# Gated cross-attention followed by a top-4 routed mixture-of-experts feed-forward layer

A Trainium2 kernel in raw Bass, and a series of changes to it. Each change is traced through the code, then its result is given.

Five engine programs run side by side and are ordered only by counting semaphores. `attend` normalises each 128-token tile, attends to the context and adds the gated result to `xs`; `route` normalises again, takes four experts per token and ranks each token within its expert, from counts that the Pool's `add_up` keeps. `attend` and `route` run as software pipelines through `pipeline`, which has an unrolled prologue, a register loop and an unrolled tail. The Vector and Tensor engines then give each choice a slot in expert-sorted tiles. The Pool gathers rows into `xg`, the turns of four tiles compute the expert layers and store to `y_rows`, and the Pool gathers results into `yg` for the Vector engine to add to `xs`.

## The inputs

The reference program's inputs, by name, type and shape:

~~~text
x: float32 [8, 256, 256]
ctx_1024: float32 [8, 120, 256]
g_xattn: float32 [1]
g_ffn: float32 [1]
L0_xattn_W: float32 [256, 256]
L0_xattn_b: float32 [256]
L0_ffn_expert_sel: float32 [64, 256]
L0_ffn_keys: float32 [64, 256, 128]
L0_ffn_values: float32 [64, 128, 256]
~~~

## The kernel

This version passes the check below.

~~~python
from contextlib import ExitStack
import concourse.bass as bass
from concourse import mybir
from concourse.bass import ds
F32 = mybir.dt.float32
BF16 = mybir.dt.bfloat16
F16 = mybir.dt.float16
I32 = mybir.dt.int32
U32 = mybir.dt.uint32
ALU = mybir.AluOpType
ACT = mybir.ActivationFunctionType
AX = mybir.AxisListType
P = 128
EPS = 1e-5
class At:
    def __init__(self, offset, register=None, step=0):
        self.offset, self.register, self.step = offset, register, step
    def __add__(self, n):
        return At(self.offset + n, self.register, self.step)
    def __sub__(self, n):
        return self + -n
    @property
    def value(self):
        return self.offset if self.register is None else self.register * self.step + self.offset
    def div(self, n):
        return At(self.offset // n, self.register, self.step // n)
    def mod(self, n):
        return self.offset % n
def row(ap, at):
    return ap[:, ds(at.value, 1), :].rearrange("p a n -> p (a n)")
def after(engine, semaphore, count, each=1):
    if count.register is None and count.offset <= 0:
        return
    engine.wait_ge(semaphore, count.value * each)
def flamingo_block(nc, x, ctx, g_xattn, g_ffn, w_q, b_q, expert_sel, keys, values, out):
    B, S, D = x.shape
    M = ctx.shape[1]
    E = expert_sel.shape[0]
    F = keys.shape[2]
    K = 4
    N = B * S
    C = D // P
    T = N // P
    TB = S // P
    U = 4
    LEAD = 3
    NT = -(-(E + (N * K - E) // P) // U) * U
    TURNS = NT // U
    NX = NT + LEAD
    HALF = B // 2 * M
    XCH = 4
    assert (D, M <= P, F, C, TB, E <= P, NT <= P) == (2 * P, True, P, 2, 2, True, True)
    x_tiles = x.rearrange("b (s p) d -> p (b s) d", p=P)
    out_tiles = out.rearrange("b (s p) d -> p (b s) d", p=P)
    xn_rows = nc.dram_tensor("xn_rows", [N, D], F32).ap()
    xn_tiles = xn_rows.rearrange("(t p) d -> p t d", p=P)
    y_rows = nc.dram_tensor("y_rows", [NT * P, D], F32).ap()
    y_tiles = y_rows.rearrange("(t p) d -> p t d", p=P)
    with ExitStack() as stack:
        def sb(name, shape, dt=F32):
            return stack.enter_context(nc.sbuf_tensor(name, shape, dt))
        def sem(name):
            return stack.enter_context(nc.semaphore(name))
        bank = stack.enter_context(nc.psum_tensor("bank", [P, 8, 512], F32))
        keys_sb = sb("keys_sb", [P, E * C, F])
        values_sb = sb("values_sb", [P, E, D])
        xs = sb("xs", [P, T, D])
        ctx_sb = sb("ctx_sb", [M, B, D])
        early_a = sb("early_a", [P, C * B * M])
        early_b = sb("early_b", [P, C * B * M])
        ctxT = early_a[:].rearrange("p (c m) -> p c m", c=C)
        wq_sb = sb("wq_sb", [P, C, D])
        bq_rows = sb("bq_rows", [C, P])
        bq_sb = sb("bq_sb", [P, C])
        m_sb = early_b[:].rearrange("p (c m) -> p c m", m=M)
        bias_row = sb("bias_row", [1, B, M])
        sel_sb = sb("sel_sb", [E, D])
        selT = sb("selT", [P, C, E])
        xn = sb("xn", [P, 4, D])
        xnT = sb("xnT", [P, 2, D])
        probs = sb("probs", [P, 2, M])
        probsT = sb("probsT", [M, 2, P])
        stats = sb("stats", [P, T, 2, 3])
        moments = sb("moments", [P, 4, T])
        mean = sb("mean", [P, T])
        var = sb("var", [P, T])
        std = sb("std", [P, T])
        rstd = sb("rstd", [P, T])
        neg_max = sb("neg_max", [P, T])
        row_sum = sb("row_sum", [P, T])
        inv_sum = sb("inv_sum", [P, T])
        gates_in = sb("gates_in", [P, 2])
        gate_tanh = sb("gate_tanh", [P, 2])
        ident = sb("ident", [P, P])
        ones_row = sb("ones_row", [1, P])
        ones_bf = sb("ones_bf", [P, P], BF16)
        before = sb("before", [P, P], BF16)
        upto = sb("upto", [P, P], BF16)
        iota_f = sb("iota_f", [P, P])
        iota_h = sb("iota_h", [P, P], F16)
        token_no = sb("token_no", [P, T])
        probs_sel = sb("probs_sel", [P, 2, E])
        top = sb("top", [P, 4, 8])
        top_at = sb("top_at", [P, 4, 8], U32)
        chosen = sb("chosen", [P, T * K, E], BF16)
        cum = sb("cum", [P, 2, K * E], BF16)
        rank = sb("rank", [P, T, E])
        picked = early_a[:, 0:4 * K * E].rearrange("p (k e) -> p k e", e=E)
        gate = sb("gate", [P, T * K])
        pos_f = sb("pos_f", [P, T * K])
        pos_i = sb("pos_i", [P, T * K], I32)
        part_i = sb("part_i", [P, 2, T * K], I32)
        lane_f = sb("lane_f", [P, T * K])
        tile_f = sb("tile_f", [P, T * K])
        base_sb = sb("base_sb", [P, E])
        count_i = sb("count_i", [E, 2], I32)
        tiles_bf = sb("tiles_bf", [E, P], BF16)
        end_f = sb("end_f", [E, 1])
        done_bf = sb("done_bf", [E, P], BF16)
        expert_of = sb("expert_of", [1, NT + 2 * U], I32)
        total_i = sb("total_i", [1, 1], I32)
        HOT = 4
        lane_hot = sb("lane_hot", [P, HOT, P], F16)
        tile_hot = sb("tile_hot", [P, HOT, P], F16)
        empty_f = sb("empty_f", [P, P])
        slot_token = sb("slot_token", [P, NX + 1], U32)
        xg, xgT = xn, xnT
        y_sb = early_b[:, 0:U * D].rearrange("p (u d) -> p u d", u=U)
        YG = 4
        yg = early_a[:, 0:YG * D].rearrange("p (u d) -> p u d", u=YG)
        hid = early_a[:, YG * D:YG * D + 2 * F].rearrange("p (u d) -> p u d", u=2)
        hidT = early_a[:, YG * D + 2 * F:YG * D + 2 * F + 2 * P].rearrange("p (u d) -> p u d", u=2)
        def pT(i): return bank[:, i, 0:D]
        def pS(i): return bank[:, 2 + i, 0:M]
        def pPT(i): return bank[0:M, 4 + i, 0:P]
        def pO(i): return bank[:, 6 + i, 0:D]
        def pL(i): return bank[:, 2 + i, 0:E]
        def pR(i): return bank[:, 4 + i, 0:E]
        def pH(i): return bank[:, 2 + i, 0:F]
        def pHT(i): return bank[:, 4 + i, 0:P]
        count_ps = bank[0:E, 6, 0:1]
        base_ps = bank[:, 6, 64:64 + E]
        end_ps = bank[0:E, 6, 192:193]
        expert_ps = bank[0:1, 6, 256:256 + P]
        total_ps = bank[0:1, 6, 448:449]
        slot_ps = bank[:, 7, 0:P]
        x_in = [sem(f"x_in{i}") for i in range(XCH)]
        ctx_in, wq_in, bq_in, sel_in, g_in = (sem(f"{n}_in") for n in ("ctx", "wq", "bq", "sel", "g"))
        weights_in = sem("weights_in")
        ident_ok, consts_ok, pool_own = sem("ident_ok"), sem("consts_ok"), sem("pool_own")
        tanh_ok, ctx_scaled = sem("tanh_ok"), sem("ctx_scaled")
        setup_t, setup_t_copied = sem("setup_t"), sem("setup_t_copied")
        setup_m, setup_m_copied = sem("setup_m"), sem("setup_m_copied")
        a_stats, m_own, var_ok, std_ok, rstd_ok = (
            sem(n) for n in ("a_stats", "m_own", "var_ok", "std_ok", "rstd_ok"))
        a_xn, a_T, a_Tc, a_S, a_max, a_exp, a_PT, a_PTc, a_O, a_inv, a_x2 = (
            sem(f"a_{n}") for n in ("xn", "T", "Tc", "S", "max", "exp", "PT", "PTc", "O", "inv", "x2"))
        b_stats, b_xn, b_T, b_Tc, b_L, b_sel, b_top, b_kept, b_at, b_hot, b_cum, b_R, b_rank = (
            sem(f"b_{n}") for n in ("stats", "xn", "T", "Tc", "L", "sel", "top", "kept", "at", "hot", "cum",
                                    "R", "rank"))
        xn_out = [sem(f"xn_out{i}") for i in range(4)]
        r_count, r_own, r_tiles, r_base, r_end, r_done, r_expert, r_experts_ok = (
            sem(f"r_{n}") for n in ("count", "own", "tiles", "base", "end", "done", "expert", "experts_ok"))
        r_hot, r_used, r_slots, r_pos_ok, r_slot_ok = (
            sem(f"r_{n}") for n in ("hot", "used", "slots", "pos_ok", "slot_ok"))
        xg_in = [sem(f"xg_in{i}") for i in range(U)]
        e_T, e_Tc, e_H, e_h, e_HT, e_hT, e_Y, e_y = (
            sem(f"e_{n}") for n in ("T", "Tc", "H", "h", "HT", "hT", "Y", "y"))
        y_out = [sem(f"y_out{i}") for i in range(U)]
        yg_in = [sem(f"yg_in{i}") for i in range(YG)]
        yg_used, out_done = sem("yg_used"), sem("out_done")
        block = stack.enter_context(nc.Block())
        def pipeline(eng, step, last, unroll):
            first = -(-(last + 2) // unroll) * unroll
            for s in range(first):
                step(At(s), s)
            with eng.Fori(first // unroll, T // unroll) as i:
                for u in range(unroll):
                    step(At(u, i, unroll), None)
            for s in range(T, T + last):
                step(At(s), s)
        def all_turns(eng, turn):
            turn(At(0))
            with eng.Fori(1, TURNS) as i:
                turn(At(0, i, U))
        def live(at, s, behind):
            return s is None or 0 <= s - behind < T
        @block.sync
        def _(sp):
            per = T // XCH
            sp.dma_start(xs[:, 0:per, :], x_tiles[:, 0:per, :]).then_inc(x_in[0], 16)
            sp.dma_start(ctx_sb[:], ctx.rearrange("b m d -> m b d")).then_inc(ctx_in, 16)
            sp.dma_start(wq_sb[:], w_q.rearrange("(c p) q -> p c q", p=P)).then_inc(wq_in, 16)
            for n in range(1, XCH):
                sp.dma_start(xs[:, n * per:(n + 1) * per, :],
                             x_tiles[:, n * per:(n + 1) * per, :]).then_inc(x_in[n], 16)
            k_src = keys.rearrange("e (c p) f -> p (e c) f", p=P)
            v_src = values.rearrange("e f d -> f e d")
            for n in range(0, E, 8):
                sp.dma_start(keys_sb[:, n * C:(n + 8) * C, :],
                             k_src[:, n * C:(n + 8) * C, :]).then_inc(weights_in, 16)
                sp.dma_start(values_sb[:, n:n + 8, :], v_src[:, n:n + 8, :]).then_inc(weights_in, 16)
            def store_xn(t):
                after(sp, b_xn, t + 1)
                sp.dma_start(xn_tiles[:, ds(t.value, 1), :], xn[:, t.mod(4):t.mod(4) + 1, :]
                             ).then_inc(xn_out[t.mod(4)], 16)
            with sp.Fori(0, T // 4) as i:
                for u in range(4):
                    store_xn(At(u, i, 4))
            sp.wait_ge(r_experts_ok, 2)
            with sp.Fori(0, TURNS) as i:
                for u in range(U):
                    t = At(u, i, U)
                    after(sp, e_y, t + 1)
                    sp.dma_start(y_tiles[:, ds(t.value, 1), :], y_sb[:, u:u + 1, :]
                                 ).then_inc(y_out[u], 16)
            with sp.Fori(0, T) as i:
                t = At(0, i, 1)
                after(sp, yg_used, t + 1, K)
                sp.dma_start(out_tiles[:, ds(t.value, 1), :], xs[:, ds(t.value, 1), :]
                             ).then_inc(out_done, 16)
            sp.wait_ge(out_done, 16 * T)
        @block.gpsimd
        def _(pool):
            pool.memset(ident[:], 0.0).then_inc(pool_own, 1)
            pool.wait_ge(pool_own, 1)
            pool.affine_select(out=ident[:], in_=ident[:], compare_op=ALU.not_equal, fill=1.0, base=0,
                               pattern=[[-1, P]], channel_multiplier=1).then_inc(ident_ok, 1)
            pool.memset(ones_row[:], 1.0).then_inc(consts_ok, 1)
            pool.memset(ones_bf[:], 1.0).then_inc(consts_ok, 1)
            pool.wait_ge(consts_ok, 2)
            pool.affine_select(out=before[:], in_=ones_bf[:], compare_op=ALU.is_gt, fill=0.0, base=0,
                               pattern=[[1, P]], channel_multiplier=-1).then_inc(consts_ok, 1)
            pool.affine_select(out=upto[:], in_=ones_bf[:], compare_op=ALU.is_ge, fill=0.0, base=0,
                               pattern=[[1, P]], channel_multiplier=-1).then_inc(consts_ok, 1)
            pool.iota(iota_f[:], pattern=[[1, P]], base=0, channel_multiplier=0,
                      allow_small_or_imprecise_dtypes=True).then_inc(consts_ok, 1)
            pool.iota(iota_h[:], pattern=[[1, P]], base=0, channel_multiplier=0,
                      allow_small_or_imprecise_dtypes=True).then_inc(consts_ok, 1)
            pool.iota(token_no[:], pattern=[[P, T]], base=1, channel_multiplier=1,
                      allow_small_or_imprecise_dtypes=True).then_inc(consts_ok, 1)
            pool.memset(cum[:, 0, :], 0.0).then_inc(consts_ok, 1)
            def add_up(t):
                after(pool, b_top, t + 1)
                pool.tensor_copy(gate[:, ds(t.value * K, K)], top[:, t.mod(4), 0:K]).then_inc(b_kept, 1)
                after(pool, b_hot, t + 1)
                after(pool, b_R, t)
                after(pool, b_cum, t)
                pool.tensor_tensor(
                    cum[:, (t.offset + 1) % 2, :], cum[:, t.mod(2), :],
                    chosen[:, ds(t.value * K, K), :].rearrange("p k e -> p (k e)"),
                    ALU.add).then_inc(b_cum, 1)
            pool.wait_ge(consts_ok, 8)
            for u in range(4):
                add_up(At(u))
            with pool.Fori(1, T // 4) as i:
                for u in range(4):
                    add_up(At(u, i, 4))
            pool.wait_ge(r_slot_ok, 2)
            for n in range(4):
                pool.wait_ge(xn_out[n], 16 * T // 4)
            for t in range(NX):
                if t >= U:
                    pool.wait_ge(e_T, t - U + 1)
                pool.indirect_dma_start(
                    xg[:, t % U, :], None, xn_rows, bass.IndirectOffsetOnAxis(ap=slot_token[:, t:t + 1], axis=0),
                    bounds_check=N - 1, oob_is_err=False).then_inc(xg_in[t % U], 16)
            for n in range(U):
                pool.wait_ge(y_out[n], 16 * TURNS)
            for n in range(T * K):
                if n >= YG:
                    pool.wait_ge(yg_used, n - YG + 1)
                pool.indirect_dma_start(
                    yg[:, n % YG, :], None, y_rows, bass.IndirectOffsetOnAxis(ap=pos_i[:, n:n + 1].bitcast(U32), axis=0),
                    bounds_check=NT * P - 1, oob_is_err=False).then_inc(yg_in[n % YG], 16)
        @block.tensor
        def _(pe):
            pe.wait_ge(ident_ok, 1)
            pe.wait_ge(ctx_in, 16)
            for n in range(B // 2):
                for b in (2 * n, 2 * n + 1):
                    for c in range(C):
                        at = ((b % 2) * C + c) * M
                        mm = pe.transpose(bank[:, 2 + n, at:at + M], ctx_sb[:, b, c * P:(c + 1) * P],
                                          ident[0:M, 0:M])
                mm.then_inc(setup_t, 1)
            pe.wait_ge(sel_in, 16)
            for c in range(C):
                mm = pe.transpose(bank[:, 6, c * E:(c + 1) * E], sel_sb[:, c * P:(c + 1) * P],
                                  ident[0:E, 0:E])
            mm.then_inc(setup_t, 1)
            pe.wait_ge(bq_in, 16)
            pe.transpose(bank[:, 7, 0:C], bq_rows[:], ident[0:C, 0:C]).then_inc(setup_t, 1)
            pe.wait_ge(wq_in, 16)
            pe.wait_ge(setup_t_copied, 6)
            banks = [2, 3, 4, 5]
            for n, (cq, half) in enumerate((cq, half) for cq in range(C) for half in range(2)):
                for c in range(C):
                    mm = pe.matmul(bank[:, banks[n], 0:HALF], wq_sb[:, c, cq * P:(cq + 1) * P],
                                   ctxT[:, c, half * HALF:(half + 1) * HALF], start=c == 0, stop=c == C - 1)
                mm.then_inc(setup_m, 1)
            for half in range(2):
                for c in range(C):
                    mm = pe.matmul(bank[0:1, 6 + half, 0:HALF], bq_sb[:, c:c + 1],
                                   ctxT[:, c, half * HALF:(half + 1) * HALF], start=c == 0, stop=c == C - 1)
                mm.then_inc(setup_m, 1)
            pe.wait_ge(setup_m_copied, 6)
            pe.wait_ge(consts_ok, 8)
            def attend(at, s):
                if live(at, s, 0):
                    t = at
                    after(pe, a_xn, t + 1)
                    after(pe, a_Tc, t - 1)
                    for c in range(C):
                        mm = pe.transpose(pT(t.mod(2))[:, c * P:(c + 1) * P],
                                          xn[:, t.mod(2), c * P:(c + 1) * P], ident[:])
                    mm.then_inc(a_T, 1)
                if live(at, s, 1):
                    t = at - 1
                    after(pe, a_Tc, t + 1)
                    after(pe, a_exp, t - 1)
                    for c in range(C):
                        pe.matmul(pS(t.mod(2)), xnT[:, t.mod(2), c * P:(c + 1) * P],
                                  row(m_sb, t.div(TB) + c * B), start=c == 0, stop=False)
                    pe.matmul(pS(t.mod(2)), ones_row[:], row(bias_row, t.div(TB)),
                              start=False, stop=True).then_inc(a_S, 1)
                if live(at, s, 2):
                    t = at - 2
                    after(pe, a_exp, t + 1)
                    after(pe, a_PTc, t - 1)
                    pe.transpose(pPT(t.mod(2)), probs[:, t.mod(2), :], ident[:]).then_inc(a_PT, 1)
                if live(at, s, 3):
                    t = at - 3
                    after(pe, a_PTc, t + 1)
                    after(pe, a_x2, t - 1)
                    pe.matmul(pO(t.mod(2)), probsT[:, t.mod(2), :], row(ctx_sb, t.div(TB)),
                              start=True, stop=True).then_inc(a_O, 1)
            pe.wait_ge(ctx_scaled, 1)
            pipeline(pe, attend, 3, 2)
            def route(at, s):
                if live(at, s, 0):
                    t = at
                    after(pe, b_xn, t + 1)
                    after(pe, b_Tc, t - 1)
                    for c in range(C):
                        mm = pe.transpose(pT(t.mod(2))[:, c * P:(c + 1) * P],
                                          xn[:, t.mod(4), c * P:(c + 1) * P], ident[:])
                    mm.then_inc(b_T, 1)
                if live(at, s, 1):
                    t = at - 1
                    after(pe, b_Tc, t + 1)
                    after(pe, b_sel, t - 1)
                    for c in range(C):
                        mm = pe.matmul(pL(t.mod(2)), xnT[:, t.mod(2), c * P:(c + 1) * P],
                                       selT[:, c, :], start=c == 0, stop=c == C - 1)
                    mm.then_inc(b_L, 1)
                if live(at, s, 4):
                    t = at - 4
                    after(pe, b_hot, t + 1)
                    after(pe, b_cum, t)
                    after(pe, b_rank, t - 1)
                    for k in range(K):
                        pe.matmul(pR(t.mod(2)), before[:], row(chosen, At(t.offset * K + k, t.register, t.step * K)),
                                  start=k == 0, stop=False)
                    for k in range(K):
                        mm = pe.matmul(pR(t.mod(2)), ones_bf[:], cum[:, t.mod(2), k * E:(k + 1) * E],
                                       start=False, stop=k == K - 1)
                    mm.then_inc(b_R, 1)
            pipeline(pe, route, 4, 4)
            pe.wait_ge(b_cum, T)
            for k in range(K):
                mm = pe.matmul(count_ps, cum[:, T % 2, k * E:(k + 1) * E], ones_bf[:, 0:1],
                               start=k == 0, stop=k == K - 1)
            mm.then_inc(r_count, 1)
            pe.wait_ge(r_tiles, 1)
            pe.matmul(base_ps, tiles_bf[:], before[0:E, 0:E], start=True, stop=True).then_inc(r_base, 1)
            pe.matmul(end_ps, upto[0:E, 0:E], tiles_bf[:, 0:1], start=True, stop=True).then_inc(r_end, 1)
            pe.matmul(total_ps, ones_bf[0:E, 0:1], tiles_bf[:, 0:1], start=True, stop=True).then_inc(r_end, 1)
            pe.wait_ge(r_done, 1)
            pe.matmul(expert_ps, ones_bf[0:E, 0:1], done_bf[:], start=True, stop=True).then_inc(r_expert, 1)
            def place(n, u):
                after(pe, r_hot, n + 1, 2)
                first = n.register is None and n.offset == 0
                pe.matmul(slot_ps, lane_hot[:, u, :], tile_hot[:, u, :], start=first, stop=False,
                          skip_group_check=True).then_inc(r_used, 1)
            for u in range(HOT):
                place(At(u), u)
            with pe.Fori(1, T * K // HOT) as i:
                for u in range(HOT):
                    place(At(u, i, HOT), u)
            pe.wait_ge(weights_in, 16 * 2 * E // 8)
            pe.wait_ge(r_experts_ok, 2)
            pe.wait_ge(r_slot_ok, 2)
            def transpose_rows(t):
                after(pe, xg_in[t.mod(U)], t.div(U) + 1, 16)
                after(pe, e_Tc, t - 1)
                for c in range(C):
                    mm = pe.transpose(pT(t.mod(2))[:, c * P:(c + 1) * P], xg[:, t.mod(U), c * P:(c + 1) * P], ident[:])
                mm.then_inc(e_T, 1)
            def hidden(t, expert):
                after(pe, e_Tc, t + 1)
                after(pe, e_h, t - 1)
                for c in range(C):
                    mm = pe.matmul(pH(t.mod(2)), xgT[:, t.mod(2), c * P:(c + 1) * P],
                                   keys_sb[:, ds(expert * C + c, 1), :].rearrange("p a n -> p (a n)"),
                                   start=c == 0, stop=c == C - 1)
                mm.then_inc(e_H, 1)
            def transpose_hidden(t):
                after(pe, e_h, t + 1)
                after(pe, e_hT, t - 1)
                pe.transpose(pHT(t.mod(2)), hid[:, t.mod(2), :], ident[:]).then_inc(e_HT, 1)
            def result(t, expert):
                after(pe, e_hT, t + 1)
                after(pe, e_y, t - 1)
                pe.matmul(pO(t.mod(2)), hidT[:, t.mod(2), :],
                          values_sb[:, ds(expert, 1), :].rearrange("p a n -> p (a n)"),
                          start=True, stop=True).then_inc(e_Y, 1)
            def experts(at, n):
                return nc.values_load_multi_w_load_instructions(
                    expert_of[0:1, ds(at.value, n)], engines=[mybir.EngineType.PE], min_val=0, max_val=E - 1,
                    skip_runtime_bounds_check_because="they are clamped where they are made")[1]
            first = experts(At(0), 4)
            transpose_rows(At(0))
            transpose_rows(At(1))
            hidden(At(0), first[0])
            transpose_rows(At(2))
            hidden(At(1), first[1])
            transpose_hidden(At(0))
            def turn(t):
                ex = experts(t, 2 * U)
                for u in range(U):
                    transpose_rows(t + u + 3)
                    hidden(t + u + 2, ex[u + 2])
                    transpose_hidden(t + u + 1)
                    result(t + u, ex[u])
            all_turns(pe, turn)
        @block.scalar
        def _(act):
            act.dma_start(sel_sb[:], expert_sel).then_inc(sel_in, 16)
            act.dma_start(bq_rows[:], b_q.rearrange("(c p) -> c p", p=P)).then_inc(bq_in, 16)
            act.dma_start(gates_in[:, 0:1], g_xattn.rearrange("(a b) -> a b", a=1).broadcast_to([P, 1])).then_inc(g_in, 16)
            act.dma_start(gates_in[:, 1:2], g_ffn.rearrange("(a b) -> a b", a=1).broadcast_to([P, 1])).then_inc(g_in, 16)
            act.wait_ge(g_in, 32)
            act.activation(gate_tanh[:], gates_in[:], ACT.Tanh).then_inc(tanh_ok, 1)
            for n in range(B // 2):
                act.wait_ge(setup_t, n + 1)
                act.copy(ctxT[:, :, 2 * n * M:2 * (n + 1) * M].rearrange("p c (b m) -> p b c m", b=2),
                         bank[:, 2 + n, 0:2 * C * M].rearrange("p (b c m) -> p b c m", b=2, c=C)
                         ).then_inc(setup_t_copied, 1)
            act.wait_ge(setup_t, 5)
            act.copy(selT[:].rearrange("p c e -> p (c e)"), bank[:, 6, 0:C * E]).then_inc(setup_t_copied, 1)
            act.wait_ge(setup_t, 6)
            act.copy(bq_sb[:], bank[:, 7, 0:C]).then_inc(setup_t_copied, 1)
            for n in range(4):
                act.wait_ge(setup_m, n + 1)
                act.copy(m_sb[:, n * B // 2:(n + 1) * B // 2, :].rearrange("p b m -> p (b m)"),
                         bank[:, 2 + n, 0:HALF]).then_inc(setup_m_copied, 1)
            for half in range(2):
                act.wait_ge(setup_m, 5 + half)
                act.copy(bias_row[:, half * B // 2:(half + 1) * B // 2, :].rearrange("p b m -> p (b m)"),
                         bank[0:1, 6 + half, 0:HALF]).then_inc(setup_m_copied, 1)
            act.wait_ge(var_ok, 1)
            act.activation(std[:], var[:], ACT.Sqrt, bias=0.0).then_inc(std_ok, 1)
            def attend(at, s):
                if live(at, s, 0):
                    t = at
                    after(act, a_T, t + 1)
                    after(act, a_S, t - 1)
                    act.copy(xnT[:, t.mod(2), :], pT(t.mod(2))).then_inc(a_Tc, 1)
                if live(at, s, 1):
                    t = at - 1
                    after(act, a_max, t + 1)
                    after(act, a_PT, t - 1)
                    act.activation(probs[:, t.mod(2), :], pS(t.mod(2)), ACT.Exp, bias=neg_max[:, ds(t.value, 1)],
                                   accum_out=row_sum[:, ds(t.value, 1)]).then_inc(a_exp, 1)
                if live(at, s, 2):
                    t = at - 2
                    after(act, a_PT, t + 1)
                    after(act, a_O, t - 1)
                    act.copy(probsT[:, t.mod(2), :], pPT(t.mod(2))).then_inc(a_PTc, 1)
            pipeline(act, attend, 2, 2)
            act.wait_ge(var_ok, 2)
            act.activation(std[:], var[:], ACT.Sqrt, bias=0.0).then_inc(std_ok, 1)
            def route(at, s):
                if live(at, s, 0):
                    t = at
                    after(act, b_T, t + 1)
                    after(act, b_L, t - 1)
                    act.copy(xnT[:, t.mod(2), :], pT(t.mod(2))).then_inc(b_Tc, 1)
                if live(at, s, 1):
                    t = at - 1
                    after(act, b_L, t + 1)
                    after(act, b_at, t - 1)
                    act.activation(probs_sel[:, t.mod(2), :], pL(t.mod(2)), ACT.Sigmoid).then_inc(b_sel, 1)
                if live(at, s, 4):
                    t = at - 4
                    after(act, b_R, t + 1)
                    act.copy(row(rank, t), pR(t.mod(2))).then_inc(b_rank, 1)
            pipeline(act, route, 4, 4)
            def rows_out(t):
                after(act, e_T, t + 1)
                after(act, e_H, t - 1)
                act.copy(xgT[:, t.mod(2), :], pT(t.mod(2))).then_inc(e_Tc, 1)
            for n in range(LEAD):
                rows_out(At(n))
            def turn(t):
                for u in range(U):
                    rows_out(t + u + 3)
                    after(act, e_Y, t + u + 1)
                    after(act, y_out[u], t.div(U), 16)
                    act.copy(y_sb[:, u, :], pO(u % 2)).then_inc(e_y, 1)
            all_turns(act, turn)
        @block.vector
        def _(dve):
            per = T // XCH
            def count_up(semaphore):
                counted = [0]
                def own(*instructions):
                    for ins in instructions:
                        ins.then_inc(semaphore, 1)
                    counted[0] += len(instructions)
                    dve.wait_ge(semaphore, counted[0])
                return own
            m_step = count_up(m_own)
            def mean_and_variance():
                even, odd = stats[:, :, 0, :], stats[:, :, 1, :]
                m_step(dve.tensor_tensor(moments[:, 0, :], even[:, :, 1], odd[:, :, 1], ALU.subtract),
                       dve.tensor_tensor(moments[:, 1, :], even[:, :, 2], odd[:, :, 2], ALU.add),
                       dve.tensor_tensor(moments[:, 2, :], even[:, :, 1], odd[:, :, 1], ALU.add))
                m_step(dve.tensor_tensor(moments[:, 3, :], moments[:, 0, :], moments[:, 0, :], ALU.mult),
                       dve.tensor_scalar(moments[:, 1, :], moments[:, 1, :], 1.0 / D, EPS, ALU.mult, ALU.add),
                       dve.tensor_scalar(mean[:], moments[:, 2, :], 0.5, None, ALU.mult))
                dve.scalar_tensor_tensor(out=var[:], in0=moments[:, 3, :], scalar=0.25, in1=moments[:, 1, :],
                                         op0=ALU.mult, op1=ALU.add).then_inc(var_ok, 1)
            for t in range(T):
                if t % per == 0:
                    dve.wait_ge(x_in[t // per], 16)
                dve.bn_stats(stats[:, t, :, :].rearrange("p a b -> p (a b)"), xs[:, t, :]).then_inc(a_stats, 1)
            dve.wait_ge(a_stats, T)
            mean_and_variance()
            dve.wait_ge(tanh_ok, 1)
            dve.wait_ge(setup_t, 4)
            dve.tensor_scalar(ctx_sb[:], ctx_sb[:], gate_tanh[0:M, 0:1], None, ALU.mult).then_inc(ctx_scaled, 1)
            dve.wait_ge(std_ok, 1)
            dve.reciprocal(rstd[:], std[:]).then_inc(rstd_ok, 1)
            dve.wait_ge(rstd_ok, 1)
            def attend(at, s):
                if live(at, s, 0):
                    t = at
                    after(dve, a_T, t - 1)
                    dve.tensor_scalar(xn[:, t.mod(2), :], row(xs, t), mean[:, ds(t.value, 1)],
                                      rstd[:, ds(t.value, 1)], ALU.subtract, ALU.mult).then_inc(a_xn, 1)
                if live(at, s, 2):
                    t = at - 2
                    after(dve, a_S, t + 1)
                    dve.tensor_reduce(neg_max[:, ds(t.value, 1)], pS(t.mod(2)), AX.X, ALU.max,
                                      negate=True).then_inc(a_max, 1)
                if live(at, s, 3):
                    t = at - 3
                    after(dve, a_exp, t + 1)
                    dve.reciprocal(inv_sum[:, ds(t.value, 1)], row_sum[:, ds(t.value, 1)]).then_inc(a_inv, 1)
                if live(at, s, 4):
                    t = at - 4
                    after(dve, a_O, t + 1)
                    after(dve, a_inv, t + 1)
                    dve.scalar_tensor_tensor(out=row(xs, t), in0=pO(t.mod(2)), scalar=inv_sum[:, ds(t.value, 1)],
                                             in1=row(xs, t), op0=ALU.mult, op1=ALU.add).then_inc(a_x2, 1)
                if live(at, s, 5):
                    t = at - 5
                    after(dve, a_x2, t + 1)
                    dve.bn_stats(stats[:, ds(t.value, 1), :, :].rearrange("p t a b -> p (t a b)"),
                                 row(xs, t)).then_inc(b_stats, 1)
            pipeline(dve, attend, 5, 2)
            dve.wait_ge(b_stats, T)
            dve.wait_ge(a_xn, T)
            mean_and_variance()
            dve.wait_ge(std_ok, 2)
            dve.reciprocal(rstd[:], std[:]).then_inc(rstd_ok, 1)
            dve.wait_ge(rstd_ok, 2)
            dve.wait_ge(a_T, T)
            dve.wait_ge(consts_ok, 8)
            def route(at, s):
                if live(at, s, 3):
                    after(dve, b_kept, at - 3 - 3)
                    after(dve, b_sel, at - 3 + 1)
                if live(at, s, 0):
                    t = at
                    after(dve, b_T, t - 3)
                    after(dve, xn_out[t.mod(4)], t.div(4), 16)
                    dve.tensor_scalar(xn[:, t.mod(4), :], row(xs, t), mean[:, ds(t.value, 1)],
                                      rstd[:, ds(t.value, 1)], ALU.subtract, ALU.mult).then_inc(b_xn, 1)
                if live(at, s, 3):
                    t = at - 3
                    dve.max(top[:, t.mod(4), :], probs_sel[:, t.mod(2), :]).then_inc(b_top, 1)
                    after(dve, b_top, t + 1)
                if live(at, s, 4):
                    t = at - 4
                    after(dve, b_at, t + 1)
                    dve.tensor_tensor(
                        chosen[:, ds(t.value * K, K), :],
                        iota_f[:, 0:E].rearrange("p (a e) -> p a e", a=1).broadcast_to([P, K, E]),
                        top_at[:, t.mod(4), 0:K].rearrange("p (k a) -> p k a", a=1).broadcast_to([P, K, E]),
                        ALU.is_equal).then_inc(b_hot, 1)
                if live(at, s, 3):
                    t = at - 3
                    dve.max_index(top_at[:, t.mod(4), :], top[:, t.mod(4), :],
                                  probs_sel[:, t.mod(2), :]).then_inc(b_at, 1)
            pipeline(dve, route, 4, 4)
            own = count_up(r_own)
            dve.wait_ge(r_count, 1)
            own(dve.tensor_scalar(count_i[:, 0:1], count_ps, float(P - 1), None, ALU.add))
            own(dve.tensor_scalar(count_i[:, 1:2], count_i[:, 0:1], P.bit_length() - 1, None,
                                  ALU.logical_shift_right))
            dve.tensor_copy(tiles_bf[:], count_i[:, 1:2].broadcast_to([E, P])).then_inc(r_tiles, 1)
            dve.wait_ge(r_end, 2)
            own(dve.tensor_scalar(base_sb[:], base_ps, float(P), None, ALU.mult))
            dve.tensor_copy(total_i[:], total_ps).then_inc(r_experts_ok, 1)
            own(dve.tensor_copy(end_f[:], end_ps))
            dve.tensor_scalar(done_bf[:], iota_f[0:E, :], end_f[:, 0:1], None, ALU.is_ge).then_inc(r_done, 1)
            dve.wait_ge(b_rank, T)
            own(dve.tensor_tensor(rank[:], rank[:],
                                  base_sb[:].rearrange("p (a e) -> p a e", a=1).broadcast_to([P, T, E]), ALU.add))
            for n in range(T // 4):
                own(dve.tensor_tensor(
                    picked.rearrange("p (t k) e -> p t k e", k=K),
                    chosen[:, n * 4 * K:(n + 1) * 4 * K, :].rearrange("p (t k) e -> p t k e", k=K),
                    rank[:, n * 4:(n + 1) * 4, :].rearrange("p t (a e) -> p t a e", a=1).broadcast_to([P, 4, K, E]),
                    ALU.mult))
                own(dve.tensor_reduce(pos_f[:, n * 4 * K:(n + 1) * 4 * K], picked, AX.X, ALU.add))
            dve.tensor_copy(pos_i[:], pos_f[:]).then_inc(r_pos_ok, 1)
            dve.wait_ge(r_pos_ok, 1)
            own(dve.tensor_scalar(part_i[:, 0, :], pos_i[:], P - 1, None, ALU.bitwise_and),
                dve.tensor_scalar(part_i[:, 1, :], pos_i[:], P.bit_length() - 1, None, ALU.logical_shift_right))
            own(dve.tensor_copy(lane_f[:], part_i[:, 0, :]),
                dve.tensor_copy(tile_f[:], part_i[:, 1, :]))
            def one_hots(n, u):
                after(dve, r_used, n - (HOT - 1))
                dve.tensor_scalar(lane_hot[:, u, :], iota_h[:], lane_f[:, ds(n.value, 1)], None,
                                  ALU.is_equal).then_inc(r_hot, 1)
                dve.tensor_scalar(tile_hot[:, u, :], iota_h[:], tile_f[:, ds(n.value, 1)],
                                  token_no[:, ds(n.div(K).value, 1)], ALU.is_equal, ALU.mult).then_inc(r_hot, 1)
            for u in range(HOT):
                one_hots(At(u), u)
            with dve.Fori(1, T * K // HOT) as i:
                for u in range(HOT):
                    one_hots(At(u, i, HOT), u)
            dve.wait_ge(r_expert, 1)
            own(dve.memset(expert_of[:], 0), dve.memset(slot_token[:], 1 << 20))
            dve.tensor_scalar(expert_of[:, 0:NT], expert_ps[:, 0:NT], float(E - 1), None,
                              ALU.min).then_inc(r_experts_ok, 1)
            dve.wait_ge(r_used, T * K)
            own(dve.tensor_scalar(empty_f[:], slot_ps, 0.0, float(2 * N), ALU.is_equal, ALU.mult))
            dve.scalar_tensor_tensor(out=slot_token[:, 0:NT], in0=slot_ps[:, 0:NT], scalar=-1.0,
                                     in1=empty_f[:, 0:NT], op0=ALU.add, op1=ALU.add).then_inc(r_slot_ok, 1)
            dve.wait_ge(b_kept, T)
            dve.tensor_scalar(gate[:], gate[:], gate_tanh[:, 1:2], None, ALU.mult).then_inc(r_slot_ok, 1)
            def relu(t):
                after(dve, e_H, t + 1)
                after(dve, e_HT, t - 1)
                dve.tensor_scalar(hid[:, t.mod(2), :], pH(t.mod(2)), 0.0, None, ALU.max).then_inc(e_h, 1)
            def hidden_out(t):
                after(dve, e_HT, t + 1)
                after(dve, e_Y, t - 1)
                dve.tensor_copy(hidT[:, t.mod(2), :], pHT(t.mod(2))).then_inc(e_hT, 1)
            relu(At(0))
            relu(At(1))
            hidden_out(At(0))
            def turn(t):
                for u in range(U):
                    relu(t + u + 2)
                    hidden_out(t + u + 1)
            all_turns(dve, turn)
            def combine(t):
                for k in range(K):
                    n = At(t.offset * K + k, t.register, t.step * K)
                    after(dve, yg_in[k], t + 1, 16)
                    after(dve, yg_used, n)
                    dve.scalar_tensor_tensor(out=row(xs, t), in0=yg[:, k, :], scalar=gate[:, ds(n.value, 1)],
                                             in1=row(xs, t), op0=ALU.mult, op1=ALU.add).then_inc(yg_used, 1)
            combine(At(0))
            with dve.Fori(1, T) as i:
                combine(At(0, i, 1))
_INS = ["x", "ctx_1024", "g_xattn", "g_ffn", "L0_xattn_W", "L0_xattn_b", "L0_ffn_expert_sel",
        "L0_ffn_keys", "L0_ffn_values"]
def kernel(**inputs):
    import numpy as np
    import concourse.bacc as bacc
    from concourse.bass_utils import run_bass_kernel_spmd
    nc = bacc.Bacc("TRN2", target_bir_lowering=False, num_devices=1)
    arrays, args = {}, []
    for name in _INS:
        a = np.ascontiguousarray(inputs[name])
        arrays[f"in_{name}"] = a
        args.append(nc.dram_tensor(f"in_{name}", a.shape, mybir.dt.from_np(a.dtype), kind="ExternalInput").ap())
    out = nc.dram_tensor("out", arrays["in_x"].shape, F32, kind="ExternalOutput").ap()
    flamingo_block(nc, *args, out)
    return run_bass_kernel_spmd(nc, [arrays], core_ids=[0]).results[0]["out"]
~~~

## The check

Each version is built for the chip and then run in the instruction-level simulator with its race detector on. The run must end, and the outputs must be finite and agree with the reference within bounds. A version can fail by a data race (a PSUM bank conflict among them), a semaphore race, a deadlock, NaN or inf, wrong values, a read of memory that it has not written, or a refusal by the build. The simulator fills memory that was never written with NaN and refuses most reads of bytes that still belong to an earlier tile.

## Change 1, to the kernel above

~~~diff
--- before.py
+++ after.py
@@ -46,6 +46,7 @@
     LEAD = 3
     NT = -(-(E + (N * K - E) // P) // U) * U
     TURNS = NT // U
+    FULL = N * K // P // U
     NX = NT + LEAD
     HALF = B // 2 * M
     XCH = 4
@@ -166,6 +167,7 @@
         xg_in = [sem(f"xg_in{i}") for i in range(U)]
         e_T, e_Tc, e_H, e_h, e_HT, e_hT, e_Y, e_y = (
             sem(f"e_{n}") for n in ("T", "Tc", "H", "h", "HT", "hT", "Y", "y"))
+        y_filled = sem("y_filled")
         y_out = [sem(f"y_out{i}") for i in range(U)]
         yg_in = [sem(f"yg_in{i}") for i in range(YG)]
         yg_used, out_done = sem("yg_used"), sem("out_done")
@@ -179,10 +181,22 @@
                     step(At(u, i, unroll), None)
             for s in range(T, T + last):
                 step(At(s), s)
-        def all_turns(eng, turn):
+        def all_turns(eng, turn, instead=None):
+            used = used_tiles(eng)
             turn(At(0))
-            with eng.Fori(1, TURNS) as i:
+            with eng.Fori(1, FULL) as i:
                 turn(At(0, i, U))
+            with eng.Fori(FULL, TURNS) as i:
+                with eng.If(used > i * U):
+                    turn(At(0, i, U))
+                if instead:
+                    with eng.Else():
+                        instead()
+        def used_tiles(eng):
+            eng.wait_ge(r_experts_ok, 2)
+            return nc.values_load_multi_w_load_instructions(
+                total_i[0:1, 0:1], engines=[eng.engine], min_val=N * K // P, max_val=NT,
+                skip_runtime_bounds_check_because="it is a sum over experts of ceil(count / P)")[1][0]
         def live(at, s, behind):
             return s is None or 0 <= s - behind < T
         @block.sync
@@ -207,13 +221,16 @@
             with sp.Fori(0, T // 4) as i:
                 for u in range(4):
                     store_xn(At(u, i, 4))
-            sp.wait_ge(r_experts_ok, 2)
-            with sp.Fori(0, TURNS) as i:
+            def store_results(t):
                 for u in range(U):
-                    t = At(u, i, U)
-                    after(sp, e_y, t + 1)
-                    sp.dma_start(y_tiles[:, ds(t.value, 1), :], y_sb[:, u:u + 1, :]
+                    after(sp, e_y, t + u + 1)
+                    sp.dma_start(y_tiles[:, ds((t + u).value, 1), :], y_sb[:, u:u + 1, :]
                                  ).then_inc(y_out[u], 16)
+            def no_results():
+                for u in range(U):
+                    sp.sem_inc(y_out[u], 16)
+            sp.wait_ge(y_filled, 16)
+            all_turns(sp, store_results, no_results)
             with sp.Fori(0, T) as i:
                 t = At(0, i, 1)
                 after(sp, yg_used, t + 1, K)
@@ -497,6 +514,8 @@
                     after(act, b_R, t + 1)
                     act.copy(row(rank, t), pR(t.mod(2))).then_inc(b_rank, 1)
             pipeline(act, route, 4, 4)
+            act.wait_ge(weights_in, 16 * 2 * E // 8)
+            act.dma_start(y_tiles[:, FULL * U:, :], values_sb[:, 0:NT - FULL * U, :]).then_inc(y_filled, 16)
             def rows_out(t):
                 after(act, e_T, t + 1)
                 after(act, e_H, t - 1)
~~~

This change runs the turns from `FULL` on only where `total_i` says they are used, has `no_results` raise `y_out` otherwise, and pre-fills the tail of `y_rows` from `values_sb`. Two things are to be checked: whether `e_T` reaches every count that the Pool's gather loop over `NX` awaits, and whether `y_out` reaches `16 * TURNS` only after every store into `y_rows` has landed.

The context copies plus two make the awaited `setup_t_copied` of 6, so B is 8, `N * K // P` is 64, `FULL` is 16 and `NT` is E + 64. The test `used > i * U` holds for the first R turns only. PE transposes three tiles ahead and four per turn, so `e_T` ends at 4R + 3. The Pool still loops `for t in range(NX)`, and tile t waits for `e_T` >= t - 3. Tile 4R + 7 needs 4R + 4, and `NX` contains it once two turns are skipped. Skipping fewer needs `used` above E + 56, a mean waste above (E - 8) / E of a tile per expert; spread counts waste about half a tile each, which stays below that for E well above 16.

So the Pool stops there. No gather into `yg` is issued, the Vector engine's `combine` waits for `yg_in[0]`, `yg_used` stays 0, and SP waits for 4 before storing tile 0.

Each `y_out[u]` gets 16 from R stores and from `TURNS` - R calls of `no_results`: exactly 16 * `TURNS`, with every store needed. That place holds, but the Pool never reaches its wait: nothing left to run raises `e_T`, which is a deadlock.

Verdict: it deadlocks.

Result: the version deadlocked.

~~~text
DeadlockException: Deadlock detected!
simulate(): machine quiescent with 6 timeline(s) still parked — deadlock:
  The program has branches, so an instruction said to be still to come may never run.
  Core 0: PL is stuck at I-769 (RegisterMove, just before kernel.py:282): e_T (Sem169) is 95 and must be >= 96. Everything found on this core that adds to it has run; PE I-2385 (Matmult, kernel.py:415) is the last in program order.
  Core 0: ACT is stuck at I-3606 (EventSemaphore): barrier_Pool_Activation_PE_DVE_SP_release (Sem97) is 0 and must be >= 1. PL I-3615 (EventSemaphore) would add 4, but comes 197 instructions after I-769, where PL is stuck.
[cut]
~~~

## Change 2, to the kernel above

~~~diff
--- before.py
+++ after.py
@@ -46,6 +46,7 @@
     LEAD = 3
     NT = -(-(E + (N * K - E) // P) // U) * U
     TURNS = NT // U
+    FULL = N * K // P // U
     NX = NT + LEAD
     HALF = B // 2 * M
     XCH = 4
@@ -166,12 +167,13 @@
         xg_in = [sem(f"xg_in{i}") for i in range(U)]
         e_T, e_Tc, e_H, e_h, e_HT, e_hT, e_Y, e_y = (
             sem(f"e_{n}") for n in ("T", "Tc", "H", "h", "HT", "hT", "Y", "y"))
+        y_filled = sem("y_filled")
         y_out = [sem(f"y_out{i}") for i in range(U)]
         yg_in = [sem(f"yg_in{i}") for i in range(YG)]
         yg_used, out_done = sem("yg_used"), sem("out_done")
         block = stack.enter_context(nc.Block())
         def pipeline(eng, step, last, unroll):
-            first = -(-(last + 2) // unroll) * unroll
+            first = -(-(last + 1) // unroll) * unroll
             for s in range(first):
                 step(At(s), s)
             with eng.Fori(first // unroll, T // unroll) as i:
@@ -179,10 +181,22 @@
                     step(At(u, i, unroll), None)
             for s in range(T, T + last):
                 step(At(s), s)
-        def all_turns(eng, turn):
+        def all_turns(eng, turn, instead=None):
+            used = used_tiles(eng)
             turn(At(0))
-            with eng.Fori(1, TURNS) as i:
+            with eng.Fori(1, FULL) as i:
                 turn(At(0, i, U))
+            with eng.Fori(FULL, TURNS) as i:
+                with eng.If(used > i * U):
+                    turn(At(0, i, U))
+                if instead:
+                    with eng.Else():
+                        instead()
+        def used_tiles(eng):
+            eng.wait_ge(r_experts_ok, 2)
+            return nc.values_load_multi_w_load_instructions(
+                total_i[0:1, 0:1], engines=[eng.engine], min_val=N * K // P, max_val=NT,
+                skip_runtime_bounds_check_because="it is a sum over experts of ceil(count / P)")[1][0]
         def live(at, s, behind):
             return s is None or 0 <= s - behind < T
         @block.sync
@@ -207,13 +221,16 @@
             with sp.Fori(0, T // 4) as i:
                 for u in range(4):
                     store_xn(At(u, i, 4))
-            sp.wait_ge(r_experts_ok, 2)
-            with sp.Fori(0, TURNS) as i:
+            def store_results(t):
                 for u in range(U):
-                    t = At(u, i, U)
-                    after(sp, e_y, t + 1)
-                    sp.dma_start(y_tiles[:, ds(t.value, 1), :], y_sb[:, u:u + 1, :]
+                    after(sp, e_y, t + u + 1)
+                    sp.dma_start(y_tiles[:, ds((t + u).value, 1), :], y_sb[:, u:u + 1, :]
                                  ).then_inc(y_out[u], 16)
+            def no_results():
+                for u in range(U):
+                    sp.sem_inc(y_out[u], 16)
+            sp.wait_ge(y_filled, 16)
+            all_turns(sp, store_results, no_results)
             with sp.Fori(0, T) as i:
                 t = At(0, i, 1)
                 after(sp, yg_used, t + 1, K)
@@ -259,12 +276,19 @@
             pool.wait_ge(r_slot_ok, 2)
             for n in range(4):
                 pool.wait_ge(xn_out[n], 16 * T // 4)
-            for t in range(NX):
-                if t >= U:
-                    pool.wait_ge(e_T, t - U + 1)
-                pool.indirect_dma_start(
-                    xg[:, t % U, :], None, xn_rows, bass.IndirectOffsetOnAxis(ap=slot_token[:, t:t + 1], axis=0),
-                    bounds_check=N - 1, oob_is_err=False).then_inc(xg_in[t % U], 16)
+            used = used_tiles(pool)
+            def gather_rows(tiles):
+                for t in tiles:
+                    if t >= U:
+                        pool.wait_ge(e_T, t - U + 1)
+                    pool.indirect_dma_start(
+                        xg[:, t % U, :], None, xn_rows,
+                        bass.IndirectOffsetOnAxis(ap=slot_token[:, t:t + 1], axis=0),
+                        bounds_check=N - 1, oob_is_err=False).then_inc(xg_in[t % U], 16)
+            gather_rows(range(LEAD + FULL * U))
+            for n in range(FULL, TURNS):
+                with pool.If(used > n * U):
+                    gather_rows(range(LEAD + n * U, LEAD + (n + 1) * U))
             for n in range(U):
                 pool.wait_ge(y_out[n], 16 * TURNS)
             for n in range(T * K):
@@ -497,6 +521,8 @@
                     after(act, b_R, t + 1)
                     act.copy(row(rank, t), pR(t.mod(2))).then_inc(b_rank, 1)
             pipeline(act, route, 4, 4)
+            act.wait_ge(weights_in, 16 * 2 * E // 8)
+            act.dma_start(y_tiles[:, FULL * U:, :], values_sb[:, 0:NT - FULL * U, :]).then_inc(y_filled, 16)
             def rows_out(t):
                 after(act, e_T, t + 1)
                 after(act, e_H, t - 1)
~~~

This change makes turns from `FULL` on, and their row gathers, conditional on `total_i`, pre-fills the tail of `y_rows`, and shortens the prologue of `pipeline`. Two things are to be checked: whether the gathers `gather_rows` issues match the transposes of the executed turns through `xg_in` and `e_T`, and whether `y_out` reaches `16 * TURNS` only after all stores have landed.

B is 8, so `FULL` is 16. The Pool and PE both load `total_i` after `r_experts_ok` >= 2, and `used > n * U` holds for the first R turns on each. The Pool issues `range(LEAD + FULL * U)`, tiles 0 to 66, then four per further used turn: 4R + 3 gathers. PE transposes three tiles ahead and four per turn: also 4R + 3. Gather t waits for `e_T` >= t - 3, so tile t - 4 has left slot t % 4. The largest wait is 4R - 1, below the final 4R + 3.

SP waits for `y_filled` >= 16 before its first store into `y_rows`, so the fill has landed. Each `y_out[u]` receives 16 from R stores and 16 from `TURNS` - R calls of `no_results`, exactly 16 * `TURNS`; one store outstanding leaves it short. The Activation engine's waits on `y_out` end before the last store of the last executed turn, hence before `no_results`.

The shorter prologue starts PE's `attend` loop at step 4 and the Vector engine's at 6. Their oldest stages begin at tile 1, so the smallest register wait is 0.

Verdict: it passes the check.

Result: the version passed the check.

## Change 3, to the kernel above

~~~diff
--- before.py
+++ after.py
@@ -171,7 +171,7 @@
         yg_used, out_done = sem("yg_used"), sem("out_done")
         block = stack.enter_context(nc.Block())
         def pipeline(eng, step, last, unroll):
-            first = -(-(last + 2) // unroll) * unroll
+            first = -(-(last + 1) // unroll) * unroll
             for s in range(first):
                 step(At(s), s)
             with eng.Fori(first // unroll, T // unroll) as i:
@@ -612,11 +612,12 @@
             own(dve.tensor_scalar(count_i[:, 1:2], count_i[:, 0:1], P.bit_length() - 1, None,
                                   ALU.logical_shift_right))
             dve.tensor_copy(tiles_bf[:], count_i[:, 1:2].broadcast_to([E, P])).then_inc(r_tiles, 1)
+            dve.wait_ge(r_base, 1)
+            own(dve.tensor_scalar(base_sb[:], base_ps, float(P), None, ALU.mult))
             dve.wait_ge(r_end, 2)
-            own(dve.tensor_scalar(base_sb[:], base_ps, float(P), None, ALU.mult))
-            dve.tensor_copy(total_i[:], total_ps).then_inc(r_experts_ok, 1)
             own(dve.tensor_copy(end_f[:], end_ps))
             dve.tensor_scalar(done_bf[:], iota_f[0:E, :], end_f[:, 0:1], None, ALU.is_ge).then_inc(r_done, 1)
+            dve.tensor_copy(total_i[:], total_ps).then_inc(r_experts_ok, 1)
             dve.wait_ge(b_rank, T)
             own(dve.tensor_tensor(rank[:], rank[:],
                                   base_sb[:].rearrange("p (a e) -> p a e", a=1).broadcast_to([P, T, E]), ALU.add))
@@ -670,16 +671,14 @@
                     relu(t + u + 2)
                     hidden_out(t + u + 1)
             all_turns(dve, turn)
-            def combine(t):
+            with dve.Fori(0, T) as i:
                 for k in range(K):
-                    n = At(t.offset * K + k, t.register, t.step * K)
+                    t = At(0, i, 1)
+                    n = At(k, i, K)
                     after(dve, yg_in[k], t + 1, 16)
                     after(dve, yg_used, n)
                     dve.scalar_tensor_tensor(out=row(xs, t), in0=yg[:, k, :], scalar=gate[:, ds(n.value, 1)],
                                              in1=row(xs, t), op0=ALU.mult, op1=ALU.add).then_inc(yg_used, 1)
-            combine(At(0))
-            with dve.Fori(1, T) as i:
-                combine(At(0, i, 1))
 _INS = ["x", "ctx_1024", "g_xattn", "g_ffn", "L0_xattn_W", "L0_xattn_b", "L0_ffn_expert_sel",
         "L0_ffn_keys", "L0_ffn_values"]
 def kernel(**inputs):
~~~

This change shortens the prologue of `pipeline`, reads `base_ps` after `r_base` alone, copies `total_ps` after `done_bf` is written, and folds `combine` into one loop. Two things are to be checked: whether the read of `base_ps` stays apart from the matmuls into `end_ps` and `total_ps`, and whether the read of `total_ps` stays apart from the matmul into `expert_ps`.

`base_ps`, `end_ps` and `total_ps` start at columns 64, 192 and 448 of bank 6. PE issues the `base_ps` matmul, which raises `r_base`, and goes straight on to the matmuls into `end_ps` and `total_ps`, which raise `r_end`. The Vector engine now reads `base_ps`, on all 128 partitions, after `dve.wait_ge(r_base, 1)`; the wait for `r_end` comes after that read. Nothing orders the read against the `end_ps` matmul, which writes partitions from 0. Different columns do not help: the Trainium skill ("PSUM — Partial Sum Buffer") states that two engines on one bank and quadrant at once collide, and that a colliding read mostly returns wrong data.

The second place is a fault too. `done_bf` raises `r_done` before `dve.tensor_copy(total_i[:], total_ps)` is issued, and PE waits only for `r_done` before writing `expert_ps`, also bank 6, partition 0.

The `base_ps` race is met first: its `own` completes before the Vector engine reaches the line that raises `r_done`. The read of `base_ps` races with the `end_ps` matmul.

Verdict: it fails with a data race.

Result: the version failed with a data race.

~~~text
PsumBankConflict: PSUM bank conflict (core 0): DVE READ(bank) and the earlier PE WRITE(bank) both use PSUM bank 6, partitions 0-31, and nothing orders them: the earlier instruction is PE instruction #341 and engine DVE is only synchronized with PE instructions through #340. Two engines may not access one 2048-byte PSUM bank within the same 32-partition quadrant at the same time, reads included and whether or not their bytes overlap (here partitions 0-63 on PE and 0-127 on DVE): the bank is one single-ported RAM per partition and the hardware does not arbitrate. On trn2 the NEFF runs to completion and NRT reports TRAINIUM_NC_ERROR_TYPE_PSUM_COLLISION (NRT_EXEC_COMPLETED_WITH_ERR, code 1004), a colliding read can return corrupted data and a colliding Activation or DVE write is mostly dropped; measured for every pairing of a PE write, an Activation read or write and a DVE read or write in one block, clean across quadrants and across banks. Order the two with a semaphore wait, or put them on different banks. (neuron-cc's scheduler fences such pairs, in a pass concourse does not run; Tile serializes the accesses to each PSUM bank.)
[cut]
~~~

## Change 4, to the kernel above

~~~diff
--- before.py
+++ after.py
@@ -171,7 +171,7 @@
         yg_used, out_done = sem("yg_used"), sem("out_done")
         block = stack.enter_context(nc.Block())
         def pipeline(eng, step, last, unroll):
-            first = -(-(last + 2) // unroll) * unroll
+            first = -(-(last + 1) // unroll) * unroll
             for s in range(first):
                 step(At(s), s)
             with eng.Fori(first // unroll, T // unroll) as i:
@@ -580,19 +580,6 @@
             dve.wait_ge(a_T, T)
             dve.wait_ge(consts_ok, 8)
             def route(at, s):
-                if live(at, s, 3):
-                    after(dve, b_kept, at - 3 - 3)
-                    after(dve, b_sel, at - 3 + 1)
-                if live(at, s, 0):
-                    t = at
-                    after(dve, b_T, t - 3)
-                    after(dve, xn_out[t.mod(4)], t.div(4), 16)
-                    dve.tensor_scalar(xn[:, t.mod(4), :], row(xs, t), mean[:, ds(t.value, 1)],
-                                      rstd[:, ds(t.value, 1)], ALU.subtract, ALU.mult).then_inc(b_xn, 1)
-                if live(at, s, 3):
-                    t = at - 3
-                    dve.max(top[:, t.mod(4), :], probs_sel[:, t.mod(2), :]).then_inc(b_top, 1)
-                    after(dve, b_top, t + 1)
                 if live(at, s, 4):
                     t = at - 4
                     after(dve, b_at, t + 1)
@@ -603,8 +590,19 @@
                         ALU.is_equal).then_inc(b_hot, 1)
                 if live(at, s, 3):
                     t = at - 3
-                    dve.max_index(top_at[:, t.mod(4), :], top[:, t.mod(4), :],
-                                  probs_sel[:, t.mod(2), :]).then_inc(b_at, 1)
+                    after(dve, b_sel, t + 1)
+                    after(dve, b_kept, t - 3)
+                    dve.max(top[:, t.mod(4), :], probs_sel[:, t.mod(2), :]).then_inc(b_top, 1)
+                if live(at, s, 0):
+                    t = at
+                    after(dve, b_T, t - 3)
+                    after(dve, xn_out[t.mod(4)], t.div(4), 16)
+                    dve.tensor_scalar(xn[:, t.mod(4), :], row(xs, t), mean[:, ds(t.value, 1)],
+                                      rstd[:, ds(t.value, 1)], ALU.subtract, ALU.mult).then_inc(b_xn, 1)
+                if live(at, s, 3):
+                    t = at - 3
+                    after(dve, b_top, t + 1)
+                    dve.max_index(top_at[:, t.mod(4), :], top[:, t.mod(4), :], probs_sel[:, t.mod(2), :]).then_inc(b_at, 1)
             pipeline(dve, route, 4, 4)
             own = count_up(r_own)
             dve.wait_ge(r_count, 1)
@@ -670,16 +668,14 @@
                     relu(t + u + 2)
                     hidden_out(t + u + 1)
             all_turns(dve, turn)
-            def combine(t):
+            with dve.Fori(0, T) as i:
                 for k in range(K):
-                    n = At(t.offset * K + k, t.register, t.step * K)
+                    t = At(0, i, 1)
+                    n = At(k, i, K)
                     after(dve, yg_in[k], t + 1, 16)
                     after(dve, yg_used, n)
                     dve.scalar_tensor_tensor(out=row(xs, t), in0=yg[:, k, :], scalar=gate[:, ds(n.value, 1)],
                                              in1=row(xs, t), op0=ALU.mult, op1=ALU.add).then_inc(yg_used, 1)
-            combine(At(0))
-            with dve.Fori(1, T) as i:
-                combine(At(0, i, 1))
 _INS = ["x", "ctx_1024", "g_xattn", "g_ffn", "L0_xattn_W", "L0_xattn_b", "L0_ffn_expert_sel",
         "L0_ffn_keys", "L0_ffn_values"]
 def kernel(**inputs):
~~~

This change reorders the Vector engine's `route` so that `chosen` comes first and `max` precedes the write of `xn`, shortens the prologue of `pipeline`, and folds `combine` into one loop. Two things are to be checked: whether each slot of `top` and `top_at` is complete when read and free when rewritten, and whether the `b_sel` and `b_kept` waits before `b_xn` can always be met.

`max` of tile t fills `top[:, t % 4]`; `max_index` and the Pool's copy into `gate` both wait for `b_top` >= t + 1. The next writer, `max` of t + 4, waits for `b_kept` >= t + 1, and `chosen` of t has already awaited `b_at` >= t + 1, so both readers are done. `chosen` reads `top_at` after that same wait. `max_index` of t + 4 rewrites the slot three steps later; `chosen` of t precedes `max_index` of t + 1, whose `b_at` was awaited meanwhile, in a queue that the Trainium skill ("PSUM — Partial Sum Buffer") calls strict FIFO.

Step s awaits `b_sel` >= s - 2 and `b_kept` >= s - 6. The sigmoid of tile s - 3 and its logits stand in step s - 2 of their engines, needing `b_xn` >= s - 1 and `b_at` >= s - 4, both raised by Vector step s - 2. The Pool's copy needs `b_top` >= s - 6 and, before it, `b_hot` >= s - 7, both from step s - 4. Nothing awaits step s itself.

`route` still loops from step 8; the `attend` loops and folded `combine` have register waits no lower than 0.

Verdict: it passes the check.

Result: the version passed the check.

## Change 5, to the kernel above

~~~diff
--- before.py
+++ after.py
@@ -171,7 +171,7 @@
         yg_used, out_done = sem("yg_used"), sem("out_done")
         block = stack.enter_context(nc.Block())
         def pipeline(eng, step, last, unroll):
-            first = -(-(last + 2) // unroll) * unroll
+            first = -(-(last + 1) // unroll) * unroll
             for s in range(first):
                 step(At(s), s)
             with eng.Fori(first // unroll, T // unroll) as i:
~~~

This change lets the register loop of `pipeline` begin after `last + 1` steps, rounded up to `unroll`, instead of `last + 2`. Two things are to be checked: whether the Tensor engine's `attend` waits correctly on `a_x2` in the loop's first pass, where `t - 1` is zero, and whether the Vector engine's `attend` covers every tile once in each stage, with the right slots.

PE's `attend` has `last` 3 and `unroll` 2, so `first` becomes 4 and the loop is `Fori(2, 8)` for T = 16. At i = 2, u = 0, the oldest stage has t = At(-3, i, 2), tile 1. `t - 1` carries a register, so `after` emits the wait, with count 2 * 2 - 4 = 0, which a semaphore always meets. No more is needed: tile 1 is the first use of `pO(1)`, bank 7, in `attend`, and `pe.wait_ge(setup_m_copied, 6)` covers the setup's use of that bank. At u = 1, tile 2 waits for `a_x2` >= 1, the read of tile 0 from `pO(0)`.

The Vector engine has `last` 5, so `first` is 6: prologue steps 0 to 5, loop 6 to 15, tail 16 to 20. Stage 5 takes tile 0, then 1 to 10, then 11 to 15; stage 4 takes 0 and 1, 2 to 11, 12 to 15. The other stages shift likewise. Slots use `offset % 2`, and the register part 2i is even, so parity matches the tile. `first` stays 4 for the Activation engine's `attend` and 8 for every `route`.

Verdict: it passes the check.

Result: the version passed the check.

## Change 6, on top of change 5

~~~diff
--- before.py
+++ after.py
@@ -166,6 +166,7 @@
         xg_in = [sem(f"xg_in{i}") for i in range(U)]
         e_T, e_Tc, e_H, e_h, e_HT, e_hT, e_Y, e_y = (
             sem(f"e_{n}") for n in ("T", "Tc", "H", "h", "HT", "hT", "Y", "y"))
+        y_filled = sem("y_filled")
         y_out = [sem(f"y_out{i}") for i in range(U)]
         yg_in = [sem(f"yg_in{i}") for i in range(YG)]
         yg_used, out_done = sem("yg_used"), sem("out_done")
@@ -670,16 +671,14 @@
                     relu(t + u + 2)
                     hidden_out(t + u + 1)
             all_turns(dve, turn)
-            def combine(t):
+            with dve.Fori(0, T) as i:
                 for k in range(K):
-                    n = At(t.offset * K + k, t.register, t.step * K)
+                    t = At(0, i, 1)
+                    n = At(k, i, K)
                     after(dve, yg_in[k], t + 1, 16)
                     after(dve, yg_used, n)
                     dve.scalar_tensor_tensor(out=row(xs, t), in0=yg[:, k, :], scalar=gate[:, ds(n.value, 1)],
                                              in1=row(xs, t), op0=ALU.mult, op1=ALU.add).then_inc(yg_used, 1)
-            combine(At(0))
-            with dve.Fori(1, T) as i:
-                combine(At(0, i, 1))
 _INS = ["x", "ctx_1024", "g_xattn", "g_ffn", "L0_xattn_W", "L0_xattn_b", "L0_ffn_expert_sel",
         "L0_ffn_keys", "L0_ffn_values"]
 def kernel(**inputs):
~~~

This change replaces `combine` and its peeled first call with one loop over all `T` tiles, and declares a semaphore `y_filled` that nothing uses. Two things are to be checked: whether the wait on `yg_used` holds for a register count of zero in the first pass, and whether `At(k, i, K)` gives the `gate` columns and `yg_used` counts that match the Pool's gathers into `yg`.

At i = 0 and k = 0, n is At(0, i, 4). It carries a register, so `after` does not return early but emits a wait for `yg_used` >= 0, met by a semaphore that starts at 0. For k = 1 to 3 the counts are 1 to 3, so each update of `row(xs, t)` waits for the update before it. In pass i, k = 0 waits for 4i, the end of the previous tile.

`At(k, i, K)` has the value 4i + k. `add_up` put the four gates of tile i in columns 4i to 4i + 3 of `gate`, so the column is right. The Pool's gather n = 4i + k goes to `yg[:, k, :]` and is gather number i + 1 on `yg_in[k]`; the loop waits for 16 * (i + 1). That gather was issued after `yg_used` >= n - 3, when the slot's previous rows had been used. All 64 increments are made, and SP's wait of 4 * (t + 1) matches.

`y_filled` only occupies one more semaphore: the kernel's own list comes to 88, against the 256 that the Trainium skill ("Trainium Kernel Development and Optimization") gives a core, of which some are reserved.

Verdict: it passes the check.

Result: the version passed the check.

## Change 7, on top of change 6

~~~diff
--- before.py
+++ after.py
@@ -166,13 +166,12 @@
         xg_in = [sem(f"xg_in{i}") for i in range(U)]
         e_T, e_Tc, e_H, e_h, e_HT, e_hT, e_Y, e_y = (
             sem(f"e_{n}") for n in ("T", "Tc", "H", "h", "HT", "hT", "Y", "y"))
-        y_filled = sem("y_filled")
         y_out = [sem(f"y_out{i}") for i in range(U)]
         yg_in = [sem(f"yg_in{i}") for i in range(YG)]
         yg_used, out_done = sem("yg_used"), sem("out_done")
         block = stack.enter_context(nc.Block())
         def pipeline(eng, step, last, unroll):
-            first = -(-(last + 1) // unroll) * unroll
+            first = -(-(last + 2) // unroll) * unroll
             for s in range(first):
                 step(At(s), s)
             with eng.Fori(first // unroll, T // unroll) as i:
~~~

This change removes the declaration of `y_filled` and lets the register loop of `pipeline` begin after `last + 2` steps, rounded up to `unroll`, instead of `last + 1`. Two things are to be checked: whether the prologue, loop and tail of `pipeline` cover every tile once in each stage for all callers, and whether no instruction left in the kernel waits on or raises `y_filled`.

T is 16. With `last + 2`, PE's `attend` (3, 2) gets `first` = 6, the Activation engine's (2, 2) gets 4, the Vector engine's (5, 2) gets 8, and each `route` (4, 4) gets 8. Each `first` divides by its `unroll`, so the loops are `Fori(3, 8)`, `Fori(2, 8)`, `Fori(4, 8)` and `Fori(2, 4)`. Steps 0 to first - 1, first to 15 and 16 to 15 + last follow one another without gap or overlap. A stage b behind takes tile s - b, and `live` keeps 0 to 15, so it sees each tile once. Inside the loop `live` is always true, and s - b lies between 2 and 15. Register counts of t - 1 are thus at least 1; PE's first `a_x2` count is 2. Slots come from `offset % 2` or `offset % 4`, and the register part is a multiple of 2 or 4.

`y_filled` occurs in the version it starts from only in the line `y_filled = sem("y_filled")`. The stores raise `y_out[u]`, the Pool waits for `y_out`, and the final loops use `yg_in`, `yg_used` and `out_done`, all still declared, so every count keeps its producer.

Verdict: it passes the check.

Result: the version passed the check.
